# A change to a kernel

A Trainium2 kernel in raw Bass. Each change is traced through the code before it is run; then its result is given, and at the end why.

## The inputs

The reference program's inputs, by name, type and shape:

~~~text
L0_attn_x: float32 [8, 256, 128]
L0_attn_Wq: float32 [128, 128]
L0_attn_bq: float32 [128]
L0_attn_Wk: float32 [128, 128]
L0_attn_bk: float32 [128]
L0_attn_Wv: float32 [128, 128]
L0_attn_bv: float32 [128]
L0_attn_Wo: float32 [128, 128]
L0_attn_bo: float32 [128]
L0_ffn_Wr: float32 [128, 8]
L0_ffn_br: float32 [8]
L0_ffn_W1: float32 [8, 128, 512]
L0_ffn_b1: float32 [8, 512]
L0_ffn_g1: float32 [8, 512]
L0_ffn_be1: float32 [8, 512]
L0_ffn_W2: float32 [8, 512, 128]
L0_ffn_b2: float32 [8, 128]
L0_ffn_g2: float32 [8, 128]
L0_ffn_be2: float32 [8, 128]
L0_c: float32 [8, 128]
L0_wmod: float32 [128, 768]
~~~

## The kernel

This version passes the check below. Parts that the changes do not touch are left out, as marked.

~~~python
import numpy as np
import concourse.bass as bass
from concourse import mybir
from contextlib import ExitStack
F32 = mybir.dt.float32
BF16 = mybir.dt.bfloat16
I32 = mybir.dt.int32
U32 = mybir.dt.uint32
# ... lines 9 to 15 stand in the diff
E, F = 8, 512
TOP = 2
C = S // P
NT = B * C
G = 4
BG = B // G
TG = NT // G
# ... lines 23 to 33 stand in the diff
U = 6
FIRST = U + (NS - 1) % U
ROUNDS = (NS - FIRST) // U
LOOPED = FIRST + ROUNDS * U
NR = NS // U + 1
RW = U + 2
NE = NR * U + U
K_ID, K_TRI, K_INV, K_FWD = 0, P, 2 * P, 2 * P + C * S
K_HM = K_FWD + C * NF
K_IOTA = K_HM + H
K_LT = K_IOTA + E
# ... lines 45 to 52 stand in the diff
B_G1 = B_BV + 1
B_BE1 = B_G1 + E * FC
B_B1 = B_BE1 + E * FC
B_N = B_B1 + E * F // P
def constants():
    c = np.zeros((P, K_N), np.float64)
    c[:, K_ID:K_ID + P] = np.eye(P)
    c[:, K_TRI:K_TRI + P] = np.triu(np.ones((P, P)), 1)
    k, n = np.arange(P)[:, None], np.arange(S)[None, :]
    turn = 2 * np.pi * ((k * n) % S) / S
    sign = 1.0 - 2.0 * (np.arange(S) % 2)
    inv = np.stack([2 * np.cos(turn) / S, 2 * np.sin(turn) / S])
    inv[0, 0] = 1.0 / S
    inv[1, 0] = sign / S
    c[:, K_INV:K_INV + 2 * S] = inv.transpose(1, 0, 2).reshape(P, 2 * S)
    fwd = np.zeros((S, NF))
    fwd[:, :P] = np.cos(turn).T
    fwd[:, P:2 * P] = np.sin(turn).T
    fwd[:, P] = sign
    fwd[:DK, S:] = np.eye(DK)
    c[:, K_FWD:K_FWD + C * NF] = fwd.reshape(C, P, NF).transpose(1, 0, 2).reshape(P, C * NF)
    c[:, K_HM:K_HM + H] = np.arange(P)[:, None] // DK == np.arange(H)[None]
    c[:, K_IOTA:K_IOTA + E] = E - np.arange(E)
    c[:, K_LT:K_LT + E * E] = np.tril(np.ones((E, E)), -1).reshape(-1)
# ... lines 77 to 89 stand in the diff
            return ctx.enter_context(nc.sbuf_tensor(name, shape, dt))
        def sem(name):
            return ctx.enter_context(nc.semaphore(name))
        cst = sb("cst", [P, K_N])
        ident = cst[:, K_ID:K_ID + P]
        inv = cst[:, K_INV:K_INV + 2 * S].rearrange("p (r n) -> p r n", r=2)
        fwd = cst[:, K_FWD:K_FWD + C * NF].rearrange("p (c n) -> p c n", c=C)
        headmask = cst[:, K_HM:K_HM + H]
        iota = cst[:, K_IOTA:K_IOTA + E]
        below = cst[:, K_LT:K_LT + E * E].rearrange("p (a b) -> p a b", a=E)
# ... lines 100 to 106 stand in the diff
        pa = sb("pa", [P, A_N])
        cT, wm = pa[:, A_C:A_C + B], pa[:, A_MOD:A_MOD + 6 * D]
# ... lines 109 to 116 left out
        brb = sb("brb", [P, E])
        w1 = sb("w1", [P, E, F])
        w2 = sb("w2", [P, E * FC, D])
        g2b = sb("g2b", [P, E, D])
        be2b = sb("be2b", [P, E, D])
# ... lines 122 to 127 left out
        b2p = sb("b2p", [3, E * D], BF16)
        ones = sb("ones", [P, P])
# ... lines 130 to 136 stand in the diff
        rowt = sb("rowt", [B, 2, 3, D])
        MB = sb("MB", [P, B, 5, D])
        st = sb("st", [P, NT, 6])
        mv = sb("mv", [P, NT, 2])
        sd = sb("sd", [P, NT])
        rs = sb("rs", [P, NT])
        HF = sb("HF", [P, B, NF])
        QK = sb("QK", [P, B, 2, 2 * D])
        TT = sb("TT", [P, 2, BG, 2, D])
        AD = sb("AD", [P, B, 2, D])
# ... lines 147 to 153 left out
        flag = sb("flag", [1, 1], I32)
        work = sb("work", [P, 1, S])
        top = sb("top", [P, 8])
# ... lines 157 to 163 stand in the diff
        eq = sb("eq", [P, NT, TOP, E])
# ... lines 165 to 191 stand in the diff
        hmv = sb("hmv", [P, U, 4])
        yst = sb("yst", [P, U, 6])
        ymv = sb("ymv", [P, U, 4])
# ... lines 195 to 205 stand in the diff
        mod_mm, mod_rows, mod_T = sem("mod_mm"), sem("mod_rows"), sem("mod_T")
        var1, std1, norm1 = sem("var1"), sem("std1"), sem("norm1")
        hf_mm, hf_cp, hf_ok = sem("hf_mm"), sem("hf_cp"), sem("hf_ok")
        qk_mm, qk_cp, qk_dc = sem("qk_mm"), sem("qk_cp"), sem("qk_dc")
        prod, dcfix = sem("prod"), sem("dcfix")
        corr, maxed, exped, topped = sem("corr"), sem("maxed"), sem("exped"), sem("topped")
# ... lines 212 to 228 stand in the diff
        f_gate, f_sum, f_gb, f_out, s_out = sem("f_gate"), sem("f_sum"), sem("f_gb"), sem("f_out"), sem("s_out")
        class Steps:
            def __init__(self, eng, s):
                self.eng, self.sem, self.n = eng, s, 0
            def mark(self, ins):
                self.n += 1
                ins.then_inc(self.sem, 1)
# ... lines 236 to 241 stand in the diff
            me.then(eng.tensor_copy(parts[:, 1, :], rest[:, 0, :]))
            me.then(eng.tensor_tensor(rest[:, 1, :], rest[:, 0, :], parts[:, 1, :], ALU.subtract))
# ... lines 244 to 267 stand in the diff
            def load_x(g):
                sp.dma_start(X[:, g * TG:(g + 1) * TG, :], x_v[:, g * TG:(g + 1) * TG, :]).then_inc(s_x[g], 16)
            load_x(0)
            sp.dma_start(pa[:, :], packa).then_inc(s_pa, 16)
            sp.dma_start(cst[:, :], const).then_inc(s_cst, 16)
            load_x(1)
            sp.dma_start(bo8[:, :], bo.rearrange("(a n) -> a n", a=1).broadcast_to([B, D])).then_inc(s_bo, 16)
            sp.dma_start(pb[:, :], packb).then_inc(s_pb, 16)
            sp.dma_start(rp[:, :], rowpack).then_inc(s_rp, 16)
# ... lines 277 to 283 stand in the diff
            sp.wait_ge(s_modw, 16)
            for n, (k0, k1_) in enumerate(((0, 2), (2, 5))):
                sp.dma_start(MB[:, :, k0:k1_, :], modrows[:, k0:k1_, :].rearrange("(a b) k d -> a b k d", a=1)
                             .broadcast_to([P, B, k1_ - k0, D])).then_inc(s_modr[n], 16)
            sp.dma_start(w1[:, :, :], W1.rearrange("e d f -> d e f")).then_inc(s_w1, 16)
# ... lines 289 to 324 stand in the diff
                for k in range(TOP):
                    sp.dma_start(Y[:, k, g * TG:(g + 1) * TG, :],
                                 results[k * T + g * TG * P:k * T + (g + 1) * TG * P, :]
# ... lines 328 to 333 left out
        def _(gp):
# ... lines 335 to 339 left out
            gp.wait_ge(s_cst, 16)
            me.mark(gp.tensor_copy(trib[:, :], cst[:, K_TRI:K_TRI + P]))
            gp.wait_ge(s_rp, 16)
# ... lines 343 to 351 stand in the diff
                gp.tensor_tensor(v, v, bqk.rearrange("p (a n) -> p a n", a=1).broadcast_to([1, BG, 2 * D]),
                                 ALU.add).then_inc(qk_dc, 1)
            gp.wait_ge(v_cp, 1)
# ... lines 355 to 357 left out
            gp.wait_ge(s_modr[0], 16)
            for b in range(B):
                if b % BG == 0:
# ... lines 361 to 395 stand in the diff
                    gp.tensor_tensor(Y[:, 0, b * C:(b + 1) * C, :], Y[:, 0, b * C:(b + 1) * C, :],
                                     MB[:, b, 4:5, :].broadcast_to([P, C, D]), ALU.mult).then_inc(f_gb, 1)
        @block.scalar
        def _(ac):
# ... lines 400 to 429 left out
                  accum_out=Z[:, b:b + 1]).then_inc(exped, 1)
            def std_second(g):
# ... lines 432 to 439 stand in the diff
                ac.wait_ge(be_mm, 2)
                for i in range(n * E * FC // 2, (n + 1) * E * FC // 2):
                    last = a(w2[:, i, :], w2[:, i, :], ACT.Copy, scale=g1c[:, i:i + 1])
                last.then_inc(w2_ok, 1)
# ... lines 444 to 452 stand in the diff
                h, w, z = (u - 1) % U, (u - 2) % U, (u - 3) % U
                if late or 2 <= t < NS + 2:
                    ac.wait_ge(l_rT, t - 1)
                    nc.scalar.copy(rT[:, w % V, :, :].rearrange("p c t -> p (c t)"), ps[:, 2 + w % 2, :]).then_inc(l_rTc, 1)
                if late or 1 <= t <= NS:
                    ac.wait_ge(l_hvar, t)
                    a(hmv[:, h, 2:3], hmv[:, h, 1:2], ACT.Sqrt, bias=eps[:, :]).then_inc(l_hstd, 1)
                if late or t < NS:
                    ac.wait_ge(l_h, t + 1)
                    a(r[:, u % V, :], ps[:, u % 2, :], ACT.Relu).then_inc(l_relu, 1)
                if late or t < NS - 1:
                    turn_rows(t + 1, (u + 1) % U)
                if late or 3 <= t < NS + 3:
                    ac.wait_ge(l_yvar, t - 2)
                    a(ymv[:, z, 2:3], ymv[:, z, 1:2], ACT.Sqrt, bias=eps[:, :]).then_inc(l_ystd, 1)
                if late or 2 <= t < NS + 2:
                    ac.wait_ge(l_y, t - 1)
                    a(yr[:, w, :], ps[:, 4 + w % 2, 0:D], ACT.Relu).then_inc(l_yrelu, 1)
            def turn_rows(t, u):
# ... lines 472 to 479 stand in the diff
                a(Y[:, 1, t, :], Y[:, 1, t, :], ACT.Copy, scale=gate[:, 1, t:t + 1]).then_inc(f_gate, 1)
        @block.vector
        def _(ve):
# ... lines 483 to 579 left out
            def second_norm(g):
                t0, t1 = g * TG, (g + 1) * TG
                ve.wait_ge(o_mm, g + 1)
                ve.wait_ge(xga_ok, (g + 1) * BG)
                me.then(v.tensor_tensor(x1[:, t0:t1, :].rearrange("p t d -> p (t d)"),
                                        xga[:, t0:t1, :].rearrange("p t d -> p (t d)"), ps[:, 4 + g, :], ALU.add))
                for t in range(t0, t1):
                    me.mark(v.bn_stats(st[:, t, :], x1[:, t, :]))
                ve.wait_ge(dve, me.n)
                for t in range(t0, t1):
                    last = v.bn_aggr(mv[:, t, :], st[:, t, :])
                last.then_inc(var2, 1)
# ... lines 592 to 635 stand in the diff
            corr_max(0)
            product(3)
# ... lines 638 to 640 left out
            divide(0)
            overflow()
# ... lines 643 to 680 stand in the diff
            v.tensor_tensor(gate[:, 1, :], ed[:, :], gate[:, 0, :], ALU.mult).then_inc(gates_ok, 1)
            ve.wait_ge(be_mm, 2)
            ve.wait_ge(s_rp, 16)
# ... lines 684 to 687 left out
            def step(t, u, turn, expert):
                late = not isinstance(t, int)
# ... lines 690 to 706 left out
                    ve.wait_ge(l_relu, t + 1)
                    v.bn_stats(hst[:, u, :], r[:, u % V, :]).then_inc(l_hst, 1)
# ... lines 709 to 729 stand in the diff
                if b % BG == BG - 1:
                    ins.then_inc(f_out, 1)
            for b in range(B):
                for t in range(b * C, (b + 1) * C):
                    ve.wait_ge(f_gate, t + 1)
                    last = v.scalar_tensor_tensor(Y[:, 0, t, :], Y[:, 0, t, :], gate[:, 0, t:t + 1], Y[:, 1, t, :], ALU.mult, ALU.add)
# ... lines 736 to 740 left out
        def _(pe):
            mm = nc.tensor.matmul
            tr = nc.tensor.transpose
# ... lines 744 to 781 left out
            def be1_w2(n):
                pe.wait_ge(s_w2, 16)
                pe.wait_ge(qk_cp, B)
                for e in range(n * 4, n * 4 + 4):
                    for c in range(FC):
                        ins = mm(ps[0:1, 2 + n, (e % 4) * D:(e % 4 + 1) * D], be1c[:, e * FC + c:e * FC + c + 1],
                                 w2[:, e * FC + c, :], start=c == 0, stop=c == FC - 1)
                ins.then_inc(be_mm, 1)
            def v_wo(h):
                for b in range(h * BH, (h + 1) * BH):
                    ins = mm(ps[:, h, (b % 4) * D:(b % 4 + 1) * D], BD[:, b, :, :].rearrange("p h i -> p (h i)"), wo,
# ... lines 793 to 797 left out
            def attention_out(g):
                for i in range(g * TG, (g + 1) * TG):
                    b, c = i // C, i % C
                    ins = mm(ps[:, 4 + g, (i % TG) * D:(i % TG + 1) * D], srt[:, b, c * P:(c + 1) * P], MM[:, b, :],
                             start=True, stop=True)
                ins.then_inc(o_mm, 1)
# ... lines 804 to 825 stand in the diff
            correlate(3)
# ... lines 827 to 835 left out
            pe.wait_ge(m_ok, B)
# ... lines 837 to 854 stand in the diff
            def turn_rows(t, u, turn):
                pe.wait_ge(s_xg[u], turn * 16 + 16)
                tr(ps[:, 6 + u % 2, 0:P], XG[:, u, 0:D], ident).then_inc(l_xT, 1)
            def step(t, u, turn, expert):
                late = not isinstance(t, int)
# ... lines 860 to 865 left out
                if has_y:
                    pe.wait_ge(l_rn, t - 1)
                    for c in range(FC):
                        ins = tr(ps[:, 2 + w % 2, c * P:(c + 1) * P], r[:, w % V, c * P:(c + 1) * P], ident)
# ... lines 870 to 879 left out
                if has_y:
# ... lines 881 to 888 left out
                    for c in range(FC):
                        ins = mm(o, rT[:, w % V, c, :], w2[:, bass.ds(ey * FC + c, 1), :].rearrange("p a d -> p (a d)"),
# ... lines 891 to 904 stand in the diff
        "packb": np.concatenate([a["Wq"], a["Wk"], a["Wv"], a["Wo"], a["Wr"], a["bv"][:, None], a["g1"].reshape(E * FC, P).T,
# ... lines 906 to 919 stand in the diff
~~~

## The check

Each version is built for the chip and then run in the instruction-level simulator with its race detector on. The run must end, and the outputs must be finite and agree with the reference within bounds. A version can fail by a data race, a semaphore race, a deadlock, NaN or inf, wrong values, a read of memory that it has not written, or a refusal by the build. The simulator fills memory that was never written with NaN and refuses most reads of bytes that still belong to an earlier tile.

## Change 1, to the kernel above

~~~diff
--- before.py
+++ after.py
@@ -9,7 +9,7 @@
 ALU = mybir.AluOpType
 ACT = mybir.ActivationFunctionType
 AX = mybir.AxisListType.X
-TENSOR, POOL = mybir.EngineType.PE, mybir.EngineType.Pool
+TENSOR, VECTOR = mybir.EngineType.PE, mybir.EngineType.DVE
 P = 128
 B, S, D = 8, 256, 128
 H, DK = 16, 8
@@ -23,11 +23,7 @@
 T = B * S
 FC = F // P
 EPS = 1e-5
-NS_MIN = TOP * T // P
 NS = (TOP * T + E * (P - 1)) // P
-ND = NS - NS_MIN
-RS = T + P
-W = D + 1
 NF = S + DK
 HALF = 2
 BH = B // HALF
@@ -45,8 +41,11 @@
 K_Q = K_LT + E * E
 K_S = K_Q + T // P
 K_M0 = K_S + NE
-K_RS = K_M0 + 1
-K_N = K_RS + E
+K_P1 = K_M0 + 1
+K_ROW = K_P1 + 1
+K_J = K_ROW + P
+K_SP = K_J + NT * TOP
+K_N = K_SP + NS
 A_C, A_MOD, A_N = 0, B, B + 6 * D
 B_QK, B_V, B_O, B_R = 0, 2 * D, 3 * D, 4 * D
 B_BV = B_R + E
@@ -77,13 +76,12 @@
     c[:, K_Q:K_Q + T // P] = P * np.arange(T // P)
     c[:, K_S:K_S + NE] = np.arange(NE)
     c[:, K_M0] = np.arange(P) != 0
-    c[:, K_RS:K_RS + E] = RS * np.arange(E)
-    i = np.arange(TOP * NT)[None, :]
-    dest = i * P + np.arange(P)[:, None]
-    unused = np.zeros(((E + ND) * P, W), np.float32)
-    unused[:, D] = (TOP * T + np.arange((E + ND) * P)).astype(np.int32).view(np.float32)
-    return c.astype(np.float32), dest.astype(np.int32), unused
-def build(nc, x, packa, packb, rowpack, bo, br, W1, W2, g2, be2, const, dest, unused, out, modrows, pairs, results):
+    c[:, K_P1] = 1 + np.arange(P)
+    c[:, K_ROW:K_ROW + P] = np.arange(P)
+    c[:, K_J:K_J + NT * TOP] = P * (np.arange(NT)[:, None] + NT * np.arange(TOP)[None]).reshape(-1)
+    c[:, K_SP:K_SP + NS] = TOP * T + P * np.arange(NS)[None, :] + np.arange(P)[:, None] + 1
+    return c.astype(np.float32)
+def build(nc, x, packa, packb, rowpack, bo, br, W1, W2, g2, be2, const, out, modrows, hrows, results):
     ctx = ExitStack()
     with ctx:
         def sb(name, shape, dt=F32):
@@ -100,7 +98,10 @@
         q128 = cst[:, K_Q:K_Q + T // P]
         siota = cst[:, K_S:K_S + NE]
         not0 = cst[:, K_M0:K_M0 + 1]
-        dst = sb("dst", [P, TOP * NT], I32)
+        plus1 = cst[:, K_P1:K_P1 + 1]
+        row128 = cst[:, K_ROW:K_ROW + P]
+        pairtile = cst[:, K_J:K_J + NT * TOP].rearrange("p (t k) -> p t k", k=TOP)
+        spare = cst[:, K_SP:K_SP + NS]
         X = sb("X", [P, NT, D])
         xn = sb("xn", [P, NT, D])
         xga = sb("xga", [P, NT, D])
@@ -130,7 +131,7 @@
         onesb = sb("onesb", [P, P], BF16)
         trib = sb("trib", [P, P], BF16)
         eps = sb("eps", [P, 1])
-        warm = sb("warm", [P, 1])
+        warm, zero = sb("warm", [P, 1]), sb("zero", [P, 1], U32)
         sg = sb("sg", [P, 4, B])
         modT = sb("modT", [P, 2, B])
         rows = sb("rows", [B, 5, D])
@@ -157,7 +158,7 @@
         VT = sb("VT", [P, B, DK])
         BD = sb("BD", [P, B, H, DK])
         MM = sb("MM", [P, B, D])
-        R = sb("R", [P, TOP, NT, W])
+        H2 = sb("H2", [P, NT, D])
         h2T = X[:, :, :]
         lgb = sb("lgb", [P, NT, E])
         lead = sb("lead", [P, NT, 8])
@@ -165,27 +166,35 @@
         sc2, score, posb = (sb(n, [P, NT, E]) for n in ("sc2", "score", "posb"))
         best = sb("best", [P, NT, 8])
         hot = sb("hot", [P, NT, TOP, E])
-        at = sb("at", [P, NT, TOP, E])
+        at = sb("at", [P, 2, NT, TOP, E])
+        place, first = sb("place", [P, NT, TOP]), sb("first", [P, NT, TOP])
+        placei, rowi = sb("placei", [P, NT, TOP], I32), sb("rowi", [P, NT, TOP], I32)
+        rowf, rest, tile = (sb(n, [P, NT, TOP]) for n in ("rowf", "rest", "tile"))
+        onerow = xn[:, :, :].rearrange("p t d -> p (t d)").bitcast(BF16).rearrange("p (j n) -> p j n", j=NT * TOP)
+        onetile = HF[:, :, :].rearrange("p b n -> p (b n)")[:, 0:NT * TOP * NS // 2].bitcast(BF16).rearrange(
+            "p (j n) -> p j n", j=NT * TOP)
+        pairid = X[:, :, :].rearrange("p t d -> p (t d)").bitcast(BF16)[:, 0:NT * TOP * 2 * NS].rearrange(
+            "p (j c n) -> p j c n", j=NT * TOP, c=2)
+        tw = sb("tw", [P, 4, NS])
+        token = sb("token", [P, NE], U32)
+        into = sb("into", [P, NE], U32)
         dm, ed, e1 = (sb(n, [P, NT]) for n in ("dm", "ed", "e1"))
         gate = sb("gate", [P, TOP, NT])
         Mb = sb("Mb", [P, NT, E], BF16)
         nt = sb("nt", [P, 4, E])
         cmpq = sb("cmpq", [P, E, T // P])
         cmpl = sb("cmpl", [P, E, E])
-        cmps = sb("cmps", [1, 2, NE, E])
-        es = sb("es", [1, 5, NE])
+        cmps = sb("cmps", [1, NE, E])
+        es = sb("es", [1, 2, NE])
         etab = sb("etab", [1, NR, RW], I32)
-        rowtab = sb("rowtab", [1, NE], I32)
-        padf = sb("padf", [1, E])
-        padtab = sb("padtab", [1, E], I32)
-        slots = sb("slots", [P, NT, TOP], U32)
-        XG = sb("XG", [P, U, W])
+        etab3 = sb("etab3", [1, NR, RW], I32)
+        XG = sb("XG", [P, U, D])
         V = 3
         reuse = QK[:, :, :, :].rearrange("p b c n -> p (b c n)")
         r = reuse[:, 0:V * F].rearrange("p (u n) -> p u n", u=V)
         rT = reuse[:, V * F:2 * V * F].rearrange("p (u c n) -> p u c n", u=V, c=FC)
         xT = reuse[:, 2 * V * F:2 * V * F + V * P].rearrange("p (u n) -> p u n", u=V)
-        meta = sb("meta", [P, U, 1])
+        src, meta = sb("src", [P, U], U32), sb("meta", [P, U], U32)
         yr = TT[:, :, :, :, :].rearrange("p r b c d -> p (r b c d)")[:, 0:U * D].rearrange("p (u d) -> p u d", u=U)
         yo = AD[:, :, :, :].rearrange("p b c n -> p (b c n)")[:, 0:U * D].rearrange("p (u d) -> p u d", u=U)
         hst = sb("hst", [P, U, 6])
@@ -195,11 +204,11 @@
         Y = QK[:, :, :, :].rearrange("p b c n -> p (b c n)").rearrange("p (k t d) -> p k t d", k=TOP, t=NT)
         x1 = xga
         ps = ctx.enter_context(nc.psum_tensor("ps", [P, 8, 512], F32))
-        s_cst, s_pa, s_pb, s_rp, s_bo, s_br, s_dst = (sem(n) for n in ("s_cst", "s_pa", "s_pb", "s_rp", "s_bo", "s_br", "s_dst"))
+        s_cst, s_pa, s_pb, s_rp, s_bo, s_br = (sem(n) for n in ("s_cst", "s_pa", "s_pb", "s_rp", "s_bo", "s_br"))
         s_x = [sem(f"s_x{g}") for g in range(G)]
         s_w1, s_w2, s_g2, s_b1r = sem("s_w1"), sem("s_w2"), sem("s_g2"), sem("s_b1r")
         s_modw, s_modr = sem("s_modw"), [sem(f"s_modr{n}") for n in range(2)]
-        s_dummy, s_padded = sem("s_dummy"), sem("s_padded")
+        s_h = sem("s_h")
         dve, act, pool = sem("dve"), sem("act"), sem("pool")
         ready = sem("ready")
         silu_ex, silu = sem("silu_ex"), sem("silu")
@@ -212,17 +221,19 @@
         ovf_in, ovf_mm, sorted_ = sem("ovf_in"), sem("ovf_mm"), sem("sorted_")
         v_mm, v_cp, bd_ok, m_mm, m_ok = sem("v_mm"), sem("v_cp"), sem("bd_ok"), sem("m_mm"), sem("m_ok")
         o_mm, xga_ok, x1_ok = sem("o_mm"), sem("xga_ok"), sem("x1_ok")
-        var2, std2, h2_ok, h2_copied, h2t_mm, h2t_cp = sem("var2"), sem("std2"), sem("h2_ok"), sem("h2_copied"), sem("h2t_mm"), sem("h2t_cp")
+        var2, std2, h2_ok, h2t_mm, h2t_cp = sem("var2"), sem("std2"), sem("h2_ok"), sem("h2t_mm"), sem("h2t_cp")
         lg_mm, lg_in, lg_ex, mask_ok, pos_mm = sem("lg_mm"), sem("lg_in"), sem("lg_ex"), sem("mask_ok"), sem("pos_mm")
-        gates_ok, slots_ok, cnt_mm, pads_ok, etab_ok, sent = sem("gates_ok"), sem("slots_ok"), sem("cnt_mm"), sem("pads_ok"), sem("etab_ok"), sem("sent")
+        gates_ok, rows_ok, tiles_ok, id_ok = sem("gates_ok"), sem("rows_ok"), sem("tiles_ok"), sem("id_ok")
+        onerow_ok, tab_mm, token_ok, into_ok, etab_ok = (sem(n) for n in (
+            "onerow_ok", "tab_mm", "token_ok", "into_ok", "etab_ok"))
         be_mm, b2_ok, w2_ok, b1_split, b2_split = sem("be_mm"), sem("b2_ok"), sem("w2_ok"), sem("b1_split"), sem("b2_split")
         s_b2w, s_b2r = sem("s_b2w"), sem("s_b2r")
         s_xg = [sem(f"s_xg{u}") for u in range(U)]
         l_xT, l_xTc, l_h, l_relu = sem("l_xT"), sem("l_xTc"), sem("l_h"), sem("l_relu")
         l_hst, l_hvar, l_hstd, l_hrs, l_rn = sem("l_hst"), sem("l_hvar"), sem("l_hstd"), sem("l_hrs"), sem("l_rn")
         l_rT, l_rTc, l_y, l_yrelu = sem("l_rT"), sem("l_rTc"), sem("l_y"), sem("l_yrelu")
-        l_yst, l_yvar, l_ystd, l_yrs, l_yn = sem("l_yst"), sem("l_yvar"), sem("l_ystd"), sem("l_yrs"), sem("l_yn")
-        l_meta = sem("l_meta")
+        l_yst, l_yvar, l_ystd, l_yrs = sem("l_yst"), sem("l_yvar"), sem("l_ystd"), sem("l_yrs")
+        l_src = sem("l_src")
         l_yg, l_yb = sem("l_yg"), sem("l_yb")
         s_res = [sem(f"s_res{u}") for u in range(U)]
         s_y = [sem(f"s_y{g}") for g in range(G)]
@@ -236,6 +247,7 @@
             def then(self, ins):
                 self.mark(ins)
                 self.eng.wait_ge(self.sem, self.n)
+        JP = 4
         def split(eng, me, whole, parts, rest):
             me.then(eng.tensor_copy(parts[:, 0, :], whole))
             me.then(eng.tensor_tensor(rest[:, 0, :], whole, parts[:, 0, :], ALU.subtract))
@@ -244,24 +256,25 @@
             return eng.tensor_copy(parts[:, 2, :], rest[:, 1, :])
         x_v = x.rearrange("b (c p) d -> p (b c) d", p=P)
         out_v = out.rearrange("b (c p) d -> p (b c) d", p=P)
-        def tiles(eng, step, lag, kind=None):
-            def row(n, t0):
+        def tiles(eng, step, more, kind=None, back=0):
+            table, origin = (etab3, U - 1) if back else (etab, U)
+            def row(table, n, t0):
                 if kind is None:
                     return lambda i: None
                 vals = nc.values_load_multi_w_load_instructions(
-                    etab[0:1, bass.ds(n, 1), :].rearrange("p a n -> p (a n)"), engines=(kind,), min_val=0, max_val=E - 1,
+                    table[0:1, bass.ds(n, 1), :].rearrange("p a n -> p (a n)"), engines=(kind,), min_val=0, max_val=E - 1,
                     skip_runtime_bounds_check_because="the table's entries are held to 0 ... E - 1 where it is made")[1]
-                return lambda i: (lambda back: vals[i - t0 - back])
-            at = row(0, 0)
-            for n in range(lag, FIRST):
-                step(n - lag, (n - lag) % U, (n - lag) // U, at(n - lag))
+                return lambda i: (lambda n: vals[i - t0 - n])
+            at = row(etab, 0, 0)
+            for n in range(FIRST):
+                step(n, n % U, n // U, at(n))
             with eng.Fori(0, ROUNDS) as j:
-                at = row(j + 1, U)
+                at = row(table, j + origin // U, origin)
                 for n in range(FIRST, FIRST + U):
-                    step(j * U + (n - lag), (n - lag) % U, j + (n - lag) // U, at(n - lag))
-            at = row(LOOPED // U, LOOPED // U * U)
-            for n in range(LOOPED, NS + 2):
-                step(n - lag, (n - lag) % U, (n - lag) // U, at(n - lag))
+                    step(j * U + n, n % U, j + n // U, at(n))
+            at = row(table, ROUNDS + origin // U, ROUNDS * U + origin)
+            for n in range(LOOPED, NS + more):
+                step(n, n % U, n // U, at(n))
         block = ctx.enter_context(nc.Block())
         @block.sync
         def _(sp):
@@ -277,7 +290,6 @@
             load_x(2)
             load_x(3)
             sp.dma_start(brb[:, :], br.rearrange("(a n) -> a n", a=1).broadcast_to([P, E])).then_inc(s_br, 16)
-            sp.dma_start(dst[:, :], dest).then_inc(s_dst, 16)
             sp.dma_start(w2[:, :, :], W2.rearrange("e (c p) d -> p (e c) d", p=P)).then_inc(s_w2, 16)
             sp.wait_ge(mod_rows, 1)
             sp.dma_start(modrows, rows[:, :, :]).then_inc(s_modw, 16)
@@ -289,36 +301,19 @@
             for a, b in ((g2b, g2), (be2b, be2)):
                 row = b.rearrange("(a e) d -> a (e d)", a=1).broadcast_to([P, E * D])
                 sp.dma_start(a[:, :, :].rearrange("p e d -> p (e d)"), row).then_inc(s_g2, 16)
-            sp.dma_start(pairs[E * RS:E * RS + ND * P, :], unused[E * P:(E + ND) * P, :]).then_inc(s_dummy, 16)
             sp.wait_ge(b1_split, 1)
             for k in range(3):
                 sp.dma_start(b1r[k:k + 1, :, :].rearrange("a e (q n) -> a (e q) n", n=E * F // P),
                              b1s[:, k, :]).then_inc(s_b1r, 16)
-            sp.wait_ge(pads_ok, 1)
-            for e in range(E):
-                row = sp.value_load(padtab[0:1, e:e + 1], min_val=e * RS, max_val=e * RS + T)
-                sp.dma_start(pairs[bass.ds(row, P), :], unused[e * P:(e + 1) * P, :]).then_inc(s_padded, 16)
+            for g in range(G):
+                sp.wait_ge(h2_ok, g + 1)
+                sp.dma_start(hrows[g * TG * P:(g + 1) * TG * P, :].rearrange("(t p) d -> p t d", p=P),
+                             H2[:, g * TG:(g + 1) * TG, :]).then_inc(s_h, 16)
             sp.wait_ge(b2_ok, 1)
             sp.dma_start(b2w[:, :], b2r.rearrange("a (q n) -> a q n", n=E * D // P)).then_inc(s_b2w, 16)
-            sp.wait_ge(etab_ok, 1)
-            sp.wait_ge(s_dummy, 16)
-            sp.wait_ge(s_padded, 16 * E)
-            sp.wait_ge(sent, 16 * TOP * NT)
-            def load(t, u):
-                row = sp.value_load(rowtab[0:1, bass.ds(t, 1)], min_val=0, max_val=E * RS + (ND - 1) * P)
-                if not isinstance(t, int) or t >= U:
-                    sp.wait_ge(l_meta, t - (U - 1))
-                sp.dma_start(XG[:, u, :], pairs[bass.ds(row, P), :]).then_inc(s_xg[u], 16)
-            for n in range(U):
-                load(n, n)
             sp.wait_ge(b2_split, 1)
             for k in range(3):
                 sp.dma_start(b2p[k:k + 1, :].rearrange("a (q n) -> a q n", n=E * D // P), b2s[:, k, :]).then_inc(s_b2r, 16)
-            with sp.Fori(1, NS // U) as j:
-                for u in range(U):
-                    load(j * U + u, u)
-            for n in range(NS // U * U, NS):
-                load(n, n % U)
             for u in range(U):
                 sp.wait_ge(s_res[u], 16 * len(range(u, NS, U)))
             for g in range(G):
@@ -343,9 +338,8 @@
             me.then(gp.tensor_scalar(bqk, bqk, float(S), None, ALU.mult))
             gp.wait_ge(s_pb, 16)
             split(gp, me, b1w, b1s, b1t).then_inc(b1_split, 1)
-            gp.wait_ge(s_dst, 16)
-            for k in range(TOP):
-                me.mark(gp.tensor_copy(R[:, k, :, D].bitcast(I32), dst[:, k * NT:(k + 1) * NT]))
+            me.mark(gp.memset(token[:, NS:NE], 0))
+            me.mark(gp.memset(zero[:, :], 0))
             for g in range(G):
                 gp.wait_ge(qk_cp, (g + 1) * BG)
                 v = QK[0:1, g * BG:(g + 1) * BG, 0, :]
@@ -361,35 +355,38 @@
                     gp.wait_ge(s_x[b // BG], 16)
                 gp.tensor_tensor(xga[:, b * C:(b + 1) * C, :], X[:, b * C:(b + 1) * C, :],
                                  MB[:, b, 1:2, :].broadcast_to([P, C, D]), ALU.add).then_inc(xga_ok, 1)
+            def next_rows(t, u):
+                gp.tensor_tensor(src[:, u:u + 1], token[:, bass.ds(t, 1)], zero[:, :], ALU.add).then_inc(l_src, 1)
+            def gather(u):
+                gp.indirect_dma_start(XG[:, u, :], None, hrows, bass.IndirectOffsetOnAxis(src[:, u:u + 1], 0)).then_inc(s_xg[u], 16)
+            def send(u):
+                gp.indirect_dma_start(results, bass.IndirectOffsetOnAxis(meta[:, u:u + 1], 0),
+                                      yo[:, u, :], None).then_inc(s_res[u], 16)
             gp.wait_ge(pool, me.n)
-            for g in range(G):
-                gp.wait_ge(h2_copied, g + 1)
-                gp.wait_ge(slots_ok, g + 1)
-                for i in range(g * TG, (g + 1) * TG):
-                    for k in range(TOP):
-                        gp.indirect_dma_start(pairs, bass.IndirectOffsetOnAxis(slots[:, i, k:k + 1], 0),
-                                              R[:, k, i, :], None).then_inc(sent, 16)
-            gp.wait_ge(etab_ok, 1)
-            gp.wait_ge(s_g2, 32)
-            def send(t, u):
-                gp.indirect_dma_start(results, bass.IndirectOffsetOnAxis(meta[:, u, 0:1].bitcast(U32), 0),
-                                      yo[:, u, :], None).then_inc(s_res[u], 16)
-            def scale(t, u, turn, expert):
-                e = expert(0)
-                gp.wait_ge(l_yn, t + 1)
-                gp.tensor_tensor(yo[:, u, :], yr[:, u, :], g2b[:, bass.ds(e, 1), :].rearrange("p a d -> p (a d)"),
-                                 ALU.mult).then_inc(l_yg, 1)
-                before = not isinstance(t, int) or t >= 1
-                if before:
-                    gp.wait_ge(l_yb, t)
-                gp.wait_ge(l_yg, t + 1)
-                gp.tensor_tensor(yo[:, u, :], yo[:, u, :], be2b[:, bass.ds(e, 1), :].rearrange("p a d -> p (a d)"),
-                                 ALU.add).then_inc(l_yb, 1)
-                if before:
-                    send(t - 1, (u - 1) % U)
-            tiles(gp, scale, 2, POOL)
-            gp.wait_ge(l_yb, NS)
-            send(NS - 1, (NS - 1) % U)
+            gp.wait_ge(token_ok, 1)
+            gp.wait_ge(s_h, 16 * G)
+            for n in range(4):
+                next_rows(n, n)
+            for n in range(3):
+                gp.wait_ge(l_src, n + 1)
+                gather(n)
+            def step(t, u, turn, expert):
+                late = not isinstance(t, int)
+                gathers, sends = late or t < NS - 3, late or t >= 4
+                if late or t >= 3:
+                    if gathers:
+                        gp.wait_ge(l_xT, t - 2)
+                if gathers:
+                    gp.wait_ge(l_src, t + 4)
+                if sends:
+                    gp.wait_ge(l_yb, t - 3)
+                if late or t < NS - 4:
+                    next_rows(t + 4, (u + 4) % U)
+                if gathers:
+                    gather((u + 3) % U)
+                if sends:
+                    send((u - 4) % U)
+            tiles(gp, step, 4)
             for g in range(G):
                 for b in range(g * BG, (g + 1) * BG):
                     gp.wait_ge(f_sum, b + 1)
@@ -432,8 +429,6 @@
                 ac.wait_ge(var2, g + 1)
                 a(sd[:, g * TG:(g + 1) * TG], mv[:, g * TG:(g + 1) * TG, 1], ACT.Sqrt, bias=eps[:, :]).then_inc(std2, 1)
             def turned(g):
-                ac.wait_ge(h2_ok, g + 1)
-                nc.scalar.copy(R[:, 1, g * TG:(g + 1) * TG, 0:D], R[:, 0, g * TG:(g + 1) * TG, 0:D]).then_inc(h2_copied, 1)
                 ac.wait_ge(h2t_mm, g + 1)
                 nc.scalar.copy(h2T[:, g * TG:(g + 1) * TG, :].rearrange("p t d -> p (t d)"), ps[:, g % 2, :]).then_inc(h2t_cp, 1)
             def scale_w2(n):
@@ -444,9 +439,11 @@
             for g in range(G):
                 std_second(g)
                 turned(g)
+            scale_w2(0)
+            ac.wait_ge(tiles_ok, 1)
+            a(pairid[:, :, 0, :], onetile, ACT.Copy, scale=plus1).then_inc(id_ok, 1)
             ac.wait_ge(lg_in, 1)
             a(ed[:, :], dm[:, :], ACT.Exp).then_inc(lg_ex, 1)
-            scale_w2(0)
             scale_w2(1)
             def step(t, u, turn, expert):
                 late = not isinstance(t, int)
@@ -472,8 +469,7 @@
                 ac.wait_ge(l_xT, t + 1)
                 nc.scalar.copy(xT[:, u % V, :], ps[:, 6 + u % 2, 0:P]).then_inc(l_xTc, 1)
             turn_rows(0, 0)
-            tiles(ac, step, 0)
-            step(NS + 2, (NS + 2) % U, (NS + 2) // U, None)
+            tiles(ac, step, 3)
             ac.wait_ge(gates_ok, 1)
             for t in range(NT):
                 ac.wait_ge(s_y[t // TG], 32)
@@ -592,44 +588,42 @@
                 ve.wait_ge(s_modr[1], 16)
                 ve.wait_ge(var2, g + 1)
                 for t in range(t0, t1):
-                    me.mark(v.scalar_tensor_tensor(R[:, 0, t, 0:D], x1[:, t, :], mv[:, t, 0:1], MB[:, t // C, 2, :],
+                    me.mark(v.scalar_tensor_tensor(H2[:, t, :], x1[:, t, :], mv[:, t, 0:1], MB[:, t // C, 2, :],
                                                    ALU.subtract, ALU.mult))
                 ve.wait_ge(std2, g + 1)
                 me.then(v.reciprocal(rs[:, t0:t1], sd[:, t0:t1]))
                 for t in range(t0, t1):
-                    last = v.scalar_tensor_tensor(R[:, 0, t, 0:D], R[:, 0, t, 0:D], rs[:, t:t + 1], MB[:, t // C, 3, :],
+                    last = v.scalar_tensor_tensor(H2[:, t, :], H2[:, t, :], rs[:, t:t + 1], MB[:, t // C, 3, :],
                                                   ALU.mult, ALU.add)
                 last.then_inc(h2_ok, 1)
-            def route(g):
-                sl = slice(g * TG, (g + 1) * TG)
+            def route(g0, g1):
+                n = (g1 - g0) * TG
+                sl = slice(g0 * TG, g1 * TG)
                 def over_t(a):
-                    return a.rearrange("p (a e) -> p a e", a=1).broadcast_to([P, TG, E])
+                    return a.rearrange("p (a e) -> p a e", a=1).broadcast_to([P, n, E])
                 def over_k(a):
-                    return a[:, sl].rearrange("p t (a e) -> p t a e", a=1).broadcast_to([P, TG, TOP, E])
+                    return a[:, sl].rearrange("p t (a e) -> p t a e", a=1).broadcast_to([P, n, TOP, E])
                 def over_e(a):
-                    return a[:, sl, 0:TOP].rearrange("p t (k a) -> p t k a", a=1).broadcast_to([P, TG, TOP, E])
+                    return a[:, sl, 0:TOP].rearrange("p t (k a) -> p t k a", a=1).broadcast_to([P, n, TOP, E])
                 ve.wait_ge(s_br, 16)
-                ve.wait_ge(lg_mm, g + 1)
-                me.then(v.tensor_tensor(lgb[:, sl, :], ps[:, 4 + g, 0:TG * E].rearrange("p (t e) -> p t e", t=TG),
-                                        over_t(brb[:, :]), ALU.add))
-                for t in range(g * TG, (g + 1) * TG):
+                ve.wait_ge(lg_mm, g1)
+                for g in range(g0, g1):
+                    gl = slice(g * TG, (g + 1) * TG)
+                    me.mark(v.tensor_tensor(lgb[:, gl, :], ps[:, 4 + g, 0:TG * E].rearrange("p (t e) -> p t e", t=TG),
+                                            brb[:, :].rearrange("p (a e) -> p a e", a=1).broadcast_to([P, TG, E]), ALU.add))
+                ve.wait_ge(dve, me.n)
+                for t in range(g0 * TG, g1 * TG):
                     me.mark(v.max(lead[:, t, :], lgb[:, t, :]))
                 ve.wait_ge(dve, me.n)
                 me.then(v.tensor_tensor(eq[:, sl, :, :], over_k(lgb), over_e(lead), ALU.is_equal))
                 me.then(v.tensor_tensor(sc2[:, sl, :], eq[:, sl, 1, :], over_t(iota), ALU.mult))
                 me.then(v.scalar_tensor_tensor(score[:, sl, :], eq[:, sl, 0, :], 2.0 * E, sc2[:, sl, :], ALU.mult, ALU.add))
-                for t in range(g * TG, (g + 1) * TG):
+                for t in range(g0 * TG, g1 * TG):
                     me.mark(v.max(best[:, t, :], score[:, t, :]))
                 ve.wait_ge(dve, me.n)
-                v.tensor_tensor(Mb[:, sl, :], score[:, sl, :], best[:, sl, 1:2].broadcast_to([P, TG, E]), ALU.is_ge).then_inc(mask_ok, 1)
+                v.tensor_tensor(Mb[:, sl, :], score[:, sl, :], best[:, sl, 1:2].broadcast_to([P, n, E]), ALU.is_ge).then_inc(mask_ok, 1)
                 me.mark(v.tensor_tensor(dm[:, sl], lead[:, sl, 1], lead[:, sl, 0], ALU.subtract))
                 me.mark(v.tensor_tensor(hot[:, sl, :, :], over_k(score), over_e(best), ALU.is_equal))
-                ve.wait_ge(pos_mm, g + 1)
-                me.then(v.tensor_tensor(posb[:, sl, :], ps[:, 4 + g, P:P + TG * E].rearrange("p (t e) -> p t e", t=TG),
-                                        over_t(cst[:, K_RS:K_RS + E]), ALU.add))
-                me.then(v.tensor_tensor(at[:, sl, :, :], hot[:, sl, :, :], over_k(posb), ALU.mult))
-                with nc.allow_low_precision("one term of each sum is not zero, and it is below 2 ** 24"):
-                    v.tensor_reduce(slots[:, sl, :], at[:, sl, :, :], AX, ALU.add).then_inc(slots_ok, 1)
             product(0)
             product(1)
             product(2)
@@ -643,38 +637,61 @@
             divide(1)
             sort_rest()
             second_norm(0)
-            route(0)
             second_norm(1)
-            for g in range(1, G):
-                if g + 1 < G:
-                    second_norm(g + 1)
-                route(g)
+            second_norm(2)
+            route(0, 2)
+            second_norm(3)
+            route(2, 3)
+            route(3, 4)
             v.memset(work[:, 0, 0:1], 0.0).then_inc(lg_in, 1)
-            ve.wait_ge(cnt_mm, 1)
-            cntp = ps[:, 6, 256:256 + E]
-            me.mark(v.tensor_tensor(padf[:, :], ps[0:1, 6, 256:256 + E], cst[0:1, K_RS:K_RS + E], ALU.add))
-            me.then(v.tensor_tensor(cmpq[:, :, :], cntp.rearrange("p (e a) -> p e a", a=1).broadcast_to([P, E, T // P]),
+            def with_hot(a, b):
+                return v.tensor_tensor(at[:, a], hot[:, :, :, :], b, ALU.mult)
+            ve.wait_ge(pos_mm, 1)
+            me.mark(v.tensor_tensor(cmpq[:, :, :], ps[:, 0, 256:256 + E].rearrange("p (e a) -> p e a", a=1).broadcast_to([P, E, T // P]),
                                     q128.rearrange("p (a q) -> p a q", a=1).broadcast_to([P, E, T // P]), ALU.is_gt))
+            me.then(with_hot(0, ps[:, 0, 0:NT * E].rearrange("p (t a e) -> p t a e", a=1, e=E).broadcast_to([P, NT, TOP, E])))
             me.mark(v.tensor_reduce(nt[:, 0, :], cmpq[:, :, :], AX, ALU.add))
-            v.tensor_copy(padtab[:, :], padf[:, :]).then_inc(pads_ok, 1)
-            ve.wait_ge(dve, me.n)
-            me.then(v.tensor_tensor(cmpl[:, :, :], below, nt[:, 0:1, :].broadcast_to([P, E, E]), ALU.mult))
-            me.then(v.tensor_reduce(nt[:, 1, :], cmpl[:, :, :], AX, ALU.add))
+            me.then(v.tensor_reduce(place[:, :, :], at[:, 0], AX, ALU.add))
+            me.mark(v.tensor_tensor(cmpl[:, :, :], below, nt[:, 0:1, :].broadcast_to([P, E, E]), ALU.mult))
+            me.then(v.tensor_copy(placei[:, :, :], place[:, :, :]))
+            me.mark(v.tensor_reduce(nt[:, 1, :], cmpl[:, :, :], AX, ALU.add))
+            me.then(v.tensor_scalar(rowi[:, :, :], placei[:, :, :], P - 1, None, ALU.bitwise_and))
+            v.tensor_copy(rowf[:, :, :], rowi[:, :, :]).then_inc(rows_ok, 1)
+            me.then(with_hot(1, nt[:, 1, :].rearrange("p (a b e) -> p a b e", a=1, b=1).broadcast_to([P, NT, TOP, E])))
+            ve.wait_ge(rows_ok, 1)
+            me.mark(v.tensor_tensor(rest[:, :, :], place[:, :, :], rowf[:, :, :], ALU.subtract))
+            me.then(v.tensor_reduce(first[:, :, :], at[:, 1], AX, ALU.add))
+            me.then(v.scalar_tensor_tensor(tile[:, :, :], rest[:, :, :], 1.0 / P, first[:, :, :], ALU.mult, ALU.add))
+            v.tensor_tensor(onetile, tile[:, :, :].rearrange("p t (k a) -> p (t k) a", a=1).broadcast_to([P, NT * TOP, NS]),
+                            siota[:, 0:NS].rearrange("p (a s) -> p a s", a=1).broadcast_to([P, NT * TOP, NS]),
+                            ALU.is_equal).then_inc(tiles_ok, 1)
+            ve.wait_ge(tiles_ok, 1)
+            v.tensor_tensor(pairid[:, :, 1, :], onetile,
+                            pairtile.rearrange("p t (k a) -> p (t k) a", a=1).broadcast_to([P, NT * TOP, NS]),
+                            ALU.mult).then_inc(id_ok, 1)
+            for j in range(0, NT * TOP, JP):
+                v.tensor_tensor(onerow[:, j:j + JP, :], row128.rearrange("p (a r) -> p a r", a=1).broadcast_to([P, JP, P]),
+                                rowf[:, :, :].rearrange("p t (k a) -> p (t k) a", a=1)[:, j:j + JP].broadcast_to([P, JP, P]),
+                                ALU.is_equal).then_inc(onerow_ok, 1)
             me.then(v.tensor_tensor(nt[:, 2, :], nt[:, 1, :], nt[:, 0, :], ALU.add))
-            me.then(v.tensor_tensor(cmps[:, 0, :, :], siota[0:1, :].rearrange("p (s a) -> p s a", a=1).broadcast_to([1, NE, E]),
+            me.then(v.tensor_tensor(cmps[:, :, :], siota[0:1, :].rearrange("p (s a) -> p s a", a=1).broadcast_to([1, NE, E]),
                                     nt[0:1, 2:3, :].broadcast_to([1, NE, E]), ALU.is_ge))
-            me.mark(v.tensor_tensor(cmps[:, 1, :, :], cmps[:, 0, :, :], nt[0:1, 0:1, :].broadcast_to([1, NE, E]), ALU.mult))
-            me.then(v.tensor_reduce(es[:, 0, :], cmps[:, 0, :, :], AX, ALU.add))
-            me.mark(v.tensor_reduce(es[:, 1, :], cmps[:, 1, :, :], AX, ALU.add))
-            me.then(v.tensor_scalar(es[:, 2, :], es[:, 0, :], float(E - 1), None, ALU.min))
-            for n0, width in ((0, U), (U, RW - U)):
-                me.mark(v.tensor_copy(etab[:, :, n0:n0 + width],
-                                      es[:, 2, n0:n0 + NR * U].rearrange("p (n u) -> p n u", u=U)[:, :, 0:width]))
-            me.then(v.tensor_tensor(es[:, 3, :], siota[0:1, :], es[:, 1, :], ALU.subtract))
-            me.then(v.tensor_scalar(es[:, 4, :], es[:, 0, :], float(RS // P), None, ALU.mult))
-            me.then(v.tensor_tensor(es[:, 2, :], es[:, 3, :], es[:, 4, :], ALU.add))
-            me.then(v.tensor_scalar(es[:, 1, :], es[:, 2, :], float(P), None, ALU.mult))
-            v.tensor_copy(rowtab[:, :], es[:, 1, :]).then_inc(etab_ok, 1)
+            me.then(v.tensor_reduce(es[:, 0, :], cmps[:, :, :], AX, ALU.add))
+            me.then(v.tensor_scalar(es[:, 1, :], es[:, 0, :], float(E - 1), None, ALU.min))
+            for table, n0 in ((etab, 0), (etab3, U - 1)):
+                rows_ = (NE - n0) // U - 1
+                for i, width in ((0, U), (U, RW - U)):
+                    last = v.tensor_copy(table[:, 0:rows_, i:i + width],
+                                         es[:, 1, n0 + i:n0 + i + rows_ * U].rearrange("p (n u) -> p n u", u=U)[:, :, 0:width])
+            last.then_inc(etab_ok, 1)
+            ve.wait_ge(tab_mm, 1)
+            me.then(v.tensor_reduce(tw[:, 1, :], ps[:, 1, 0:2 * NS].rearrange("p (c s) -> p s c", c=2), AX, ALU.add))
+            me.mark(v.tensor_scalar(tw[:, 2, :], tw[:, 1, :], float(T), float(-T), ALU.is_gt, ALU.mult))
+            me.then(v.scalar_tensor_tensor(tw[:, 3, :], tw[:, 1, :], 0.0, spare, ALU.is_equal, ALU.mult))
+            me.then(v.scalar_tensor_tensor(tw[:, 0, :], tw[:, 1, :], -1.0, tw[:, 2, :], ALU.add, ALU.add))
+            v.tensor_scalar(token[:, 0:NS], tw[:, 0, :], 0.0, None, ALU.max).then_inc(token_ok, 1)
+            v.scalar_tensor_tensor(into[:, 0:NS], tw[:, 1, :], -1.0, tw[:, 3, :], ALU.add, ALU.add).then_inc(into_ok, 1)
+            ve.wait_ge(into_ok, 1)
             ve.wait_ge(lg_ex, 1)
             me.then(v.tensor_scalar(e1[:, :], ed[:, :], 1.0, None, ALU.add))
             me.then(v.reciprocal(gate[:, 0, :], e1[:, :]))
@@ -709,21 +726,24 @@
                 if has_z:
                     ve.wait_ge(l_ystd, t - 2)
                     v.reciprocal(ymv[:, z, 3:4], ymv[:, z, 2:3]).then_inc(l_yrs, 1)
+                    e = expert(3)
+                    v.scalar_tensor_tensor(yr[:, z, :], yr[:, z, :], ymv[:, z, 0:1], g2b[:, bass.ds(e, 1), :].rearrange("p a d -> p (a d)"),
+                                           ALU.subtract, ALU.mult).then_inc(l_yg, 1)
                 if has_h:
                     if late or t >= U:
                         ve.wait_ge(s_res[u], turn * 16)
                     ve.wait_ge(l_hst, t + 1)
-                    v.tensor_copy(meta[:, u, :].bitcast(I32), XG[:, u, D:W].bitcast(I32)).then_inc(l_meta, 1)
+                    v.tensor_copy(meta[:, u:u + 1], into[:, bass.ds(t, 1)])
                     v.bn_aggr(hmv[:, u, 0:2], hst[:, u, :]).then_inc(l_hvar, 1)
                 if has_z:
-                    ve.wait_ge(l_yrs, t - 2)
-                    v.tensor_scalar(yr[:, z, :], yr[:, z, :], ymv[:, z, 0:1], ymv[:, z, 3:4],
-                                    ALU.subtract, ALU.mult).then_inc(l_yn, 1)
+                    ve.wait_ge(l_yg, t - 2)
+                    v.scalar_tensor_tensor(yo[:, z, :], yr[:, z, :], ymv[:, z, 3:4], be2b[:, bass.ds(e, 1), :].rearrange("p a d -> p (a d)"),
+                                           ALU.mult, ALU.add).then_inc(l_yb, 1)
                 if late or 2 <= t < NS + 2:
                     ve.wait_ge(l_yrelu, t - 1)
                     v.bn_stats(yst[:, y, :], yr[:, y, :]).then_inc(l_yst, 1)
-            tiles(ve, step, 0)
-            step(NS + 2, (NS + 2) % U, (NS + 2) // U, None)
+            ve.wait_ge(s_g2, 32)
+            tiles(ve, step, 3, VECTOR, back=3)
             def final(b):
                 ve.wait_ge(f_gb, b + 1)
                 ins = v.tensor_tensor(xn[:, b * C:(b + 1) * C, :], Y[:, 0, b * C:(b + 1) * C, :], x1[:, b * C:(b + 1) * C, :], ALU.add)
@@ -804,22 +824,31 @@
             def logits(g):
                 pe.wait_ge(h2_ok, g + 1)
                 for i in range(g * TG, (g + 1) * TG):
-                    ins = tr(ps[:, g % 2, (i % TG) * D:(i % TG + 1) * D], R[:, 0, i, 0:D], ident)
+                    ins = tr(ps[:, g % 2, (i % TG) * D:(i % TG + 1) * D], H2[:, i, :], ident)
                 ins.then_inc(h2t_mm, 1)
                 pe.wait_ge(h2t_cp, g + 1)
                 for i in range(g * TG, (g + 1) * TG):
                     ins = mm(ps[:, 4 + g, (i % TG) * E:(i % TG + 1) * E], h2T[:, i, :], wr, start=True, stop=True)
                 ins.then_inc(lg_mm, 1)
-            def places(g):
-                pe.wait_ge(mask_ok, g + 1)
-                o, t0 = ps[:, 4 + g, P:P + TG * E], g * TG
-                ins = mm(o, trib[:, :], Mb[:, t0:t0 + TG, :].rearrange("p t e -> p (t e)"), start=True, stop=False,
-                         skip_group_check=True)
-                for j in range(t0 + TG - 1):
-                    first = max(j + 1 - t0, 0)
-                    ins = mm(o[:, first * E:TG * E], onesb[:, :], Mb[:, j:j + 1, :].broadcast_to([P, TG - first, E]),
-                             start=False, stop=j == t0 + TG - 2, skip_group_check=True)
+            def places():
+                pe.wait_ge(mask_ok, 3)
+                o = ps[:, 0, 0:NT * E]
+                mm(o, trib[:, :], Mb[:, :, :].rearrange("p t e -> p (t e)"), start=True, stop=False, skip_group_check=True)
+                for j in range(NT - 1):
+                    mm(o[:, (j + 1) * E:NT * E], onesb[:, :], Mb[:, j:j + 1, :].broadcast_to([P, NT - 1 - j, E]),
+                       start=False, stop=j == NT - 2, skip_group_check=True)
+                for j in range(NT):
+                    ins = mm(ps[:, 0, 256:256 + E], onesb[:, :], Mb[:, j, :], start=False, stop=j == NT - 1,
+                             skip_group_check=True)
                 ins.then_inc(pos_mm, 1)
+            def slot_table():
+                pe.wait_ge(id_ok, 2)
+                for j in range(NT * TOP):
+                    if j % JP == 0:
+                        pe.wait_ge(onerow_ok, j // JP + 1)
+                    ins = mm(ps[:, 1, 0:2 * NS], onerow[:, j, :], pairid[:, j, :, :].rearrange("p c n -> p (c n)"),
+                             start=j == 0, stop=j == NT * TOP - 1)
+                ins.then_inc(tab_mm, 1)
             correlate(0)
             correlate(1)
             correlate(2)
@@ -837,18 +866,13 @@
             for g in range(G):
                 attention_out(g)
             logits(0)
-            places(0)
             be1_w2(0)
             logits(1)
-            for g in range(1, G):
-                if g + 1 < G:
-                    logits(g + 1)
-                places(g)
-                if g == 1:
-                    be1_w2(1)
-            for i in range(NT):
-                ins = mm(ps[:, 6, 256:256 + E], onesb[:, :], Mb[:, i, :], start=i == 0, stop=i == NT - 1)
-            ins.then_inc(cnt_mm, 1)
+            be1_w2(1)
+            logits(2)
+            logits(3)
+            places()
+            slot_table()
             pe.wait_ge(etab_ok, 1)
             pe.wait_ge(s_w1, 16)
             pe.wait_ge(s_b1r, 48)
@@ -891,14 +915,14 @@
                                  start=False, stop=c == FC - 1)
                     ins.then_inc(l_y, 1)
             turn_rows(0, 0, 0)
-            tiles(pe, step, 0, TENSOR)
+            tiles(pe, step, 2, TENSOR)
 def kernel(**inputs):
     from concourse import bacc
     from concourse.bass_utils import run_bass_kernel_spmd
     nc = bacc.Bacc("TRN2", target_bir_lowering=False, num_devices=1)
     a = {n.removeprefix("L0_").removeprefix("attn_").removeprefix("ffn_"):
          np.asarray(v) for n, v in inputs.items()}
-    table, dest, unused = constants()
+    table = constants()
     arrays = {
         "x": a["x"],
         "packa": np.concatenate([a["c"].T, a["wmod"]], 1),
@@ -906,14 +930,14 @@
                                  a["be1"].reshape(E * FC, P).T, a["b1"].reshape(P, E * F // P)], 1),
         "rowpack": np.concatenate([a["b2"].reshape(-1), a["bq"], a["bk"]])[None],
         "bo": a["bo"], "br": a["br"], "W1": a["W1"], "W2": a["W2"], "g2": a["g2"], "be2": a["be2"],
-        "const": table, "dest": dest, "unused": unused,
+        "const": table,
     }
     arrays = {n: np.ascontiguousarray(v) for n, v in arrays.items()}
     args = [nc.dram_tensor(n, v.shape, mybir.dt.from_np(v.dtype), kind="ExternalInput").ap() for n, v in arrays.items()]
     out = nc.dram_tensor("out", [B, S, D], F32, kind="ExternalOutput").ap()
     modrows = nc.dram_tensor("modrows", [B, 5, D], F32).ap()
-    pairs = nc.dram_tensor("pairs", [E * RS + ND * P, W], F32).ap()
-    results = nc.dram_tensor("results", [TOP * T + (E + ND) * P, D], F32).ap()
-    build(nc, *args, out, modrows, pairs, results)
+    hrows = nc.dram_tensor("hrows", [T, D], F32).ap()
+    results = nc.dram_tensor("results", [TOP * T + NS * P, D], F32).ap()
+    build(nc, *args, out, modrows, hrows, results)
     r = run_bass_kernel_spmd(nc, [arrays], core_ids=[0])
     return r.results[0]["out"]
~~~

### Trace

1. The diff in order.
   - Constants: `dest` and `unused` go. `plus1`, `row128`, `pairtile` and `spare` are added.
   - SBUF: `R` becomes `H2`. `at` gains a dimension. `onerow`, `onetile` and `pairid` alias xn, HF and X. `token`, `into`, `src` and `etab3` are new.
   - Semaphores: `slots_ok`, `cnt_mm`, `sent` and `l_meta` go. `rows_ok`, `tiles_ok`, `id_ok`, `tab_mm`, `token_ok`, `into_ok` and `l_src` come.
   - `tiles` loses its lag and gains `more` and `back`.
   - SP stores H2 to `hrows`. Pool gathers and sends.
   - ACT writes half of `pairid`.
   - DVE: `route` takes a range, the slot arithmetic moves after all routes, and DVE applies g2 and be2.
   - PE: `places` runs once in bank 0 and `slot_table` uses bank 1.

2. Sizes. T = 2048, NT = 16, NS = 5112 // 128 = 39, FIRST = 8, ROUNDS = 5, LOOPED = 38, NR = 7, NE = 48. `onerow` needs 32·128 = 4096 bf16, all of xn. `onetile` needs 624 of HF's 2112 words, and `pairid` 2496 of X's 4096 bf16. `H2` is smaller than the removed `R`, so space closes.

3. Expert tables. For n0 = 0, rows_ = 7 and the second copy ends at es index 48. For n0 = 5, rows_ = 6 and it ends at 47. DVE reads row j of `etab3` with origin 5: n = 8..13 with `expert(3)` gives indices 0..5, tile 6j + n − 3. The tail uses row 5, n = 38..41, indices 0..3, tiles 35..38. The unwritten row 6 is never read. PE reads row j + 1 of `etab` at indices up to 7, within RW = 8.

4. Does the single `places` group keep its bits in bank 0? The first matmul has start=True, and per the Trainium skill's PSUM page that clears the 2 KiB bank's bits. The count columns at 256 then start clear, overwrite once and accumulate. Bank 0 last held h2t of g = 2, and `pe.wait_ge(h2t_cp, g + 1)` covers ACT's copy. The three `route` calls give `mask_ok` = 3, the awaited value.

5. Slot table values. Each (row, tile) cell receives one pair: `plus1` (1..128) plus a multiple of 128 up to 3968, all exact in bf16. Then tw1 − 1 is the pair number, minus T for a second choice. An empty cell gives token 0 after the max, and into = TOP·T + P·n + p, inside `results`. `id_ok` ≥ 2 needs both the ACT and the DVE write.

6. Can PE overwrite bank 1 before DVE reduces it? PE passes `etab_ok` early, but `turn_rows(0, 0, 0)` waits on s_xg[0]. That gather follows `token_ok`, which DVE sends after the reduce. Closed.

7. DVE operands in the slot arithmetic, line by line. `route` ends with:
   `v.tensor_tensor(Mb[:, sl, :], ...).then_inc(mask_ok, 1)`
   `me.mark(v.tensor_tensor(dm[:, sl], ...))`
   `me.mark(v.tensor_tensor(hot[:, sl, :, :], ...))`
   For route(0, 2) and route(2, 3), the following route has `ve.wait_ge(dve, me.n)`, which covers their parts of `hot`. For route(3, 4) the next instructions are `v.memset(work...)`, `ve.wait_ge(pos_mm, 1)`, `me.mark(...cmpq...)` and `me.then(with_hot(0, ...))`.

8. Which wait orders route(3, 4)'s write of `hot[:, 12:16]` with `with_hot(0)`, which reads all of `hot`? `me.mark` only increments `dve`. `me.then` waits after its own instruction is issued, so its wait comes after the read. `pos_mm` follows PE's wait on `mask_ok` = 3, and that increment belongs to the Mb instruction, two instructions before `hot`. So `pos_mm` does not prove `hot`. `lg_in` is sent after `hot`, but DVE waits on nothing derived from it before this read.

9. Does queue order close it? The VectorE page says the DRAIN does not make a same-engine read-after-write safe and that a semaphore is needed. It also measures that one intervening DVE op removes the stale read. Here memset and cmpq intervene, so silicon may well read right values. No increment and wait order the pair, however, and a race detector working on semaphores sees an unordered write and read. In the earlier code `me.then` on posb stood between `hot` and the product into `at`, and its wait covered `hot`. That instruction is removed here.

10. Remaining arithmetic on DVE. `place`, `rowi`, `first`, `tile`, `nt` and `es` each follow a `me.then` or the `rows_ok` wait. `pairid[:, :, 1, :]` follows `tiles_ok`. In the loop, `ymv[:, z, 3:4]` is read after the wait on `l_yg`, signalled by an instruction after the reciprocal on the same strict-FIFO queue. The `etab` tables are followed by the `into_ok` wait.

11. Pool loop. Step t gathers tile t + 3 into slot (t − 3) % 6, and `l_xT` ≥ t − 2 proves tile t − 3 was transposed. In the loop's last trip, t = 37, it copies token 41 and gathers tile 40; tokens 39..47 were memset to 0. Step 42 sends tile 38, the last.

12. `src` reuse. Step t writes slot (t + 4) % 6, last used by the gather of tile t − 2, while `l_xT` ≥ t − 2 proves only tiles through t − 3. At t = 2, slot 0 is rewritten with no `l_xT` wait at all. Whether the gather still reads its offsets after issue is not stated by the Trainium skill, so this is a second possible race, not a certain one.

13. `meta` and `yo` reuse. DVE step t waits s_res[u] ≥ 16·turn, which covers the send of tile t − 6, before writing `meta`. `yo` of tile t − 3 is covered by the same wait three steps earlier. Pool step t needs tile t − 4's `l_yb` from DVE step t − 1, which needs gathers only up to tile t, and tile t + 2 was issued by then. No cycle.

14. Weighing. Values, indices, tables, banks and progress close. The read of `hot` by `with_hot(0)` has no wait after its last write on any schedule. The `src` reuse ranks second. The forecast is a data race reported on `hot`; a pass would require the detector to treat DVE queue order as ordering.

Verdict before the run: it fails with a data race (chance of passing: 13 in 100).

### Result

The version failed with a data race.

~~~text
RaceCondition: Single-core race (core 0)
READ(hot) without proper synchronization with prior op WRITE(hot) which is DVE instruction #248, but this READ is only synchronized with DVE instructions through #246.
Prior Instruction I-1189 : DVE TensorTensor out=[dt.float32@hot_set+192:[[256, 128], [1, 64]]] in=[dt.float32@score_set+96:[[128, 128], [8, 4], [0, 2], [1, 8]], dt.float32@best_set+96:[[128, 128], [8, 4], [1, 2], [0, 8]]] op=AluOpType.is_equal  update:S[dve]++1
Current Instruction I-1193 : DVE TensorTensor out=[dt.float32@at_set:[[512, 128], [1, 256]]] in=[dt.float32@hot_set:[[256, 128], [1, 256]], dt.float32@ps_set:[[4096, 128], [8, 16], [0, 2], [1, 8]]] op=AluOpType.mult  update:S[dve]++1
~~~

## Trying a fix

Steps 7 to 9 found it: WRITE(hot), #248 and I-1189, is the `hot` line of route(3, 4); I-1193 is `with_hot(0, ...)`, covered only through #246, the `Mb` write. A `dve` wait after `pos_mm` must supply the order. Step 12's `src` overwrite is mended too.

~~~diff
--- before.py
+++ after.py
@@ -374,7 +374,7 @@
                 late = not isinstance(t, int)
                 gathers, sends = late or t < NS - 3, late or t >= 4
-                if late or t >= 3:
+                if late or t >= 2:
                     if gathers:
-                        gp.wait_ge(l_xT, t - 2)
+                        gp.wait_ge(l_xT, t - 1)
                 if gathers:
                     gp.wait_ge(l_src, t + 4)
@@ -648,4 +648,5 @@
                 return v.tensor_tensor(at[:, a], hot[:, :, :, :], b, ALU.mult)
             ve.wait_ge(pos_mm, 1)
+            ve.wait_ge(dve, me.n)
             me.mark(v.tensor_tensor(cmpq[:, :, :], ps[:, 0, 256:256 + E].rearrange("p (e a) -> p e a", a=1).broadcast_to([P, E, T // P]),
                                     q128.rearrange("p (a q) -> p a q", a=1).broadcast_to([P, E, T // P]), ALU.is_gt))
~~~

The new wait counts every marked DVE instruction, `hot` included, so the product reads finished data; it adds no increment. On Pool, `l_xT` at t - 1 proves that the gather of tile t - 2 has landed before its `src` slot is rewritten. That gather was issued five steps earlier, so no cycle arises. A second fault behind the first, in an aliased buffer or in the PSUM counts, is the remaining risk; a pass is more likely than not. Chance of passing: 77 in 100.

The patched version passed the check.

The run confirms that the patched version passes; it was not run on a chip. The `dve` wait cures the fault. The Pool hunk, not tested alone, adds missing order for `src` reuse only at t = 2 and 3. "That gather was issued five steps earlier" is false at t = 2 to 4: gathers 0 to 2 precede the loop. "No cycle arises" rests partly on left-out PE lines.

## Why change 1 failed

The deciding rule comes from the message: DVE's queue order is not counted as synchronization, and of DVE's own earlier work a wait on another engine's increment proves only what that engine's waits had proved. Before the change, the `me.then` on `posb` protected these lines. The Trainium skill's VectorE page agrees that a same-engine read-after-write is not safe, but measured that one intervening DVE op removes the stale read. Here two intervene, so likely only the checker objects.

The trace in hindsight. The forecast was right. Steps 8 and 9 decided it. Step 13's gather bound rests partly on left-out PE lines.

Step 12's second suspicion, the reuse of `src`, was not reached by the failing run. In that version at t = 2, slot 0 is rewritten without an `l_xT` wait, and at t = 3 the wait proves tile 0 while slot 1 belongs to the gather of tile 1. Step 12 missed that the reuse is closed from t = 4 on: Pool then also waits for `l_yb` of t − 3 before `next_rows`. DVE gives that increment in step t − 1 after its wait for `l_relu` of t, and ACT's relu for it comes after ACT's wait for `l_xT` of t, so tile t − 1 was already transposed. The patched version waits for `l_xT` of t − 1 from t = 2 on, which proves that tile t − 2 was transposed and so its gather had landed. Whether the checker would have reported the reuse was not run.

To carry over. When arithmetic is moved out of a routine in a raw semaphore kernel, check which removed wait covered the routine's last marked write, and whether the new reader's cross-engine wait proves that write or only an earlier instruction.
